# A change to a kernel

A Trainium2 kernel in raw Bass. Each change is traced through the code before it is run; then its result is given, and at the end why.

## The inputs

From the reference program:

~~~python
kernel_name = 'mk_conv_seq_d2_conv_nchw256_r4_1c3e29'
~~~

The reference program's inputs, by name, type and shape:

~~~text
x: float32 [32, 64, 16, 16]
L0_conv_gamma: float32 [64]
L0_conv_beta: float32 [64]
L1_conv_tm1_w: float32 [4, 64, 3, 3]
L1_conv_tm1_b: float32 [4]
L1_conv_tr1_w: float32 [2, 64, 3, 3]
L1_conv_tr1_b: float32 [2]
L1_conv_dcn1_w: float32 [64, 64, 3, 3]
L1_conv_bn1_g: float32 [64]
L1_conv_bn1_b: float32 [64]
L1_conv_tm2_w: float32 [4, 64, 3, 3]
L1_conv_tm2_b: float32 [4]
L1_conv_tr2_w: float32 [2, 64, 3, 3]
L1_conv_tr2_b: float32 [2]
L1_conv_dcn2_w: float32 [64, 64, 3, 3]
L1_conv_bn2_g: float32 [64]
L1_conv_bn2_b: float32 [64]
~~~

## The kernel

This version passes the check below. Parts that the changes do not touch are left out, as marked.

~~~python
from contextlib import ExitStack
from itertools import accumulate
import concourse.bass as bass
from concourse import mybir
F32 = mybir.dt.float32
F16 = mybir.dt.float16
U32 = mybir.dt.uint32
ALU = mybir.AluOpType
ACT = mybir.ActivationFunctionType
P = 128
B, C, H, W = 32, 64, 16, 16
HW = H * W
PAIRS = B // 2
TAPS = 9
HALVES = HW // P
ROWS_PER_CHUNK = P // W
PH, PW = H + 2, W + 2
OFFS = 6
TILE_COLS = 32
TAP_ROWS = 2 * OFFS
ROW_STEP = 10
TAP_ROW = [4 + k for k in range(TAPS)]
CENTRE = TAPS // 2
WC_COLS = (TAPS - 1) * TAP_ROWS + TILE_COLS
# ... lines 25 to 31 left out
JOINS = [slice(sum(JOIN_PAIRS[:j]), sum(JOIN_PAIRS[:j + 1])) for j in range(len(JOIN_PAIRS))]
BLOCK_TAPS = 3
BLOCKS = TAPS // BLOCK_TAPS
ACT_TAPS = 2
ROW_CODES, COL_CODES, COARSE, REST = slice(0, 8), slice(8, 24), slice(24, 28), slice(28, 32)
FEATS = 32
BLOCK_ROWS = BLOCK_TAPS * FEATS
BLOCK_COLS = BLOCK_TAPS * C
SLOTS = 4
SLICES = HW // C
SLICE_BLOCKS = BLOCKS * SLICES
SPOTS = SLICE_BLOCKS * BLOCK_TAPS
PLACES = 4 * SPOTS
SLICE_PLACES = PLACES // SLICES
PLACE_SCALE = 32.0
# ... lines 47 to 57 stand in the diff
CODES = 16
CONST16_COLS = 3 * P + CODES
def wait(eng, sem, value):
    if isinstance(value, int) and value <= 0:
        return
    eng.wait_ge(sem, value)
# ... lines 64 to 71 left out
def program(nc, x, consts, consts16, conv_w, conv_b, dcn_w, vecs, out):
    x_dram = x.rearrange("(t i) c h w -> (i c) t (h w)", i=2)
    out_dram = out.rearrange("(t i) c h w -> (i c) t (h w)", i=2)
    with ExitStack() as ctx:
# ... lines 76 to 79 left out
        def sem(name):
            return ctx.enter_context(nc.semaphore(name))
        xs = sb("xs", [P, PAIRS, HW])
        raw = sb("raw", [P, PAIRS, HW])
        cst = sb("cst", [P, CONST_COLS])
        cst16 = sb("cst16", [P, CONST16_COLS], F16)
        wc = sb("wc", [P, 2, WC_COLS + C])
        bc = sb("bc", [P, 2])
# ... lines 88 to 91 left out
        xpad = [sb(f"xpad{i}", [P, PH, PW]) for i in range(2)]
        conv_sb = sb("conv_sb", [P, HW])
        moved = sb("moved", [P, HW])
        place = sb("place", [P, SPOTS, 2, 2])
        near = sb("near", [P, SPOTS, 2, 2], F16)
        dist = sb("dist", [P, SPOTS, 2, 2])
        row_sign = sb("row_sign", [P, SPOTS, 2], F16)
        flags = sb("flags", [P, SPOTS, 2, CODES], F16)
        col_code = sb("col_code", [P, SPOTS, 8], F16)
        row_weight = sb("row_weight", [P, SPOTS, 2])
        corner = sb("corner", [P, SPOTS, 4])
        feats = sb("feats", [P, SLICE_BLOCKS, SLOTS, FEATS], F16)
        feat_rows = sb("feat_rows", [P, 2, SLICE_BLOCKS, P], F16)
        minus2 = sb("minus2", [P, 1])
        S = sb("S", [P, 2, HALVES, BLOCK_TAPS, 2 * HW])
        Z = sb("Z", [P, 2, 2, HALVES, BLOCK_COLS])
# ... lines 108 to 121 left out
        scale0 = sb("scale0", [P, PAIRS])
        shift0 = sb("shift0", [P, PAIRS])
# ... lines 124 to 131 left out
        bscale = sb("bscale", [P, 2])
        bshift = sb("bshift", [P, 2])
        build_ps = ps("build_ps", [P, BLOCK_TAPS, 512])
        z_ps = ps("z_ps", [P, 2, 512])
        acc_ps = ps("acc_ps", [P, 2, 512])
        side_ps = ps("side_ps", [P, 2, HW])
        ident = cst[:, CONSTS["ident"][0]:CONSTS["ident"][1]]
# ... lines 139 to 145 stand in the diff
        evens = cst16[:, 3 * P:CONST16_COLS].rearrange("p (n e) -> p n e", e=2)
        iota = cst[:, CONSTS["iota"][0]:CONSTS["iota"][1]]
        taken = feats[:, :, 0:BLOCK_TAPS, :]
        place_ps = side_ps[:, 1, 0:PLACES].rearrange("p (n s k) -> p n s k", s=SLICES, k=4 * BLOCK_TAPS)
        halves = (slice(0, C), slice(C, P))
        xn = raw
        xn_t = S[:, 0, 0, :, :]
        x_in = [sem(f"x_in{i}") for i in range(X_CHUNKS)]
# ... lines 154 to 159 stand in the diff
        sums_ready = sem("sums_ready")
        rinv_step = sem("rinv_step")
        norms = sem("norms")
        setup_dve = sem("setup_dve")
        xn_by_act = sem("xn_by_act")
        xn_by_dve = sem("xn_by_dve")
        xn_turned = sem("xn_turned")
        xn_t_ready = sem("xn_t_ready")
        gram_step = sem("gram_step")
# ... lines 169 to 174 stand in the diff
        pe_gate = sem("pe_gate")
        conv_done = sem("conv_done")
        conv_copied = sem("conv_copied")
        shifted_by_sp = sem("shifted_by_sp")
# ... lines 179 to 182 left out
        feat_step = sem("feat_step")
# ... lines 184 to 186 left out
        rows_by_dve = sem("rows_by_dve")
# ... lines 188 to 202 left out
        bn_ready = sem("bn_ready")
        residual = sem("residual")
        joined = sem("joined")
        rectified = sem("rectified")
        stored = sem("stored")
        block = ctx.enter_context(nc.Block())
        def by_taps(T, layer):
# ... lines 210 to 216 stand in the diff
                rows = slice(TAP_ROW[k], TAP_ROW[k] + (TAP_ROWS - 1) * ROW_STEP + 1, ROW_STEP)
                eng.dma_start(moved[rows, max(0, -by):HW - max(0, by)],
                              conv_sb[rows, max(0, by):HW + min(0, by)]).then_inc(shifted, 16)
        @block.sync
        def _(sp):
            for g in range(X_CHUNKS):
                chunk = slice(g * CHUNK_PAIRS, (g + 1) * CHUNK_PAIRS)
                sp.dma_start(xs[:, chunk, :], x_dram[:, chunk, :]).then_inc(x_in[g], 16)
                if g == 0:
                    sp.dma_start(ident, consts[:, 0:CONSTS["fold"][0]]).then_inc(ident_in, 16)
            sp.wait_ge(x_in[X_CHUNKS - 2], 16)
            sp.dma_start(cst[:, CONSTS["fold"][0]:CONST_COLS], consts[:, CONSTS["fold"][0]:CONST_COLS]).then_inc(consts_in, 16)
            sp.dma_start(cst16[:, :], consts16).then_inc(consts16_in, 16)
            def shift(T, layer, after_places=False):
                sp.wait_ge(masked, by_taps(T, layer))
                sp.sem_inc(turn_gate, 1)
                if after_places:
                    sp.wait_ge(places_done, T)
                move_taps(sp, SP_TAPS, shifted_by_sp)
            def turn_feats(T, parity):
                sp.wait_ge(feat_step, FEAT_OPS * (T + 1))
                sp.sem_inc(turn_gate, 1)
                wait(sp, built, BLOCKS * (T - 1))
                sp.sem_inc(turn_gate, 1)
# ... lines 241 to 246 stand in the diff
                turn_feats(first + 1, 1)
                def body(T, parity, index):
                    if index is None or index < PAIRS - 3:
                        shift(T + 3, layer, index == 0)
# ... lines 251 to 254 left out
            for j, pairs in enumerate(JOINS):
                sp.wait_ge(rectified, j + 1)
                sp.dma_start(out_dram[:, pairs, :], raw[:, pairs, :]).then_inc(stored, 16)
            sp.wait_ge(stored, 16 * len(JOINS))
        @block.gpsimd
        def _(pool):
            pool.memset(bc[:, :], 0.0).then_inc(cleared, 1)
            pool.memset(bc_centre[:, :], 0.0).then_inc(cleared, 1)
            pool.memset(pick[:, :], 0.0).then_inc(cleared, 1)
            pool.memset(xpad[0][:, :, :], 0.0).then_inc(cleared, 1)
            pool.memset(xpad[1][:, :, :], 0.0).then_inc(cleared, 1)
            pool.memset(minus2[:, :], -2.0).then_inc(cleared, 1)
            pool.memset(moved[:, :], 0.0).then_inc(cleared, 1)
            pool.memset(feats[:, :, :, :].rearrange("p n j f -> p (n j f)"), 0.0).then_inc(cleared, 1)
            pool.wait_ge(cleared, 2)
            pool.dma_start(wc[:, :, :], conv_w).then_inc(weights_in, 16)
            for i in range(2):
                rows = slice(i * C, (i + 1) * C)
                pool.dma_start(vec[rows, :], vecs).then_inc(weights_in, 16)
                at = TAP_ROW[CENTRE] + i * OFFS * ROW_STEP
                pool.dma_start(bc_centre[at:at + (OFFS - 1) * ROW_STEP + 1:ROW_STEP, :], conv_b).then_inc(weights_in, 16)
                pool.dma_start(bc[i * OFFS:(i + 1) * OFFS, :], conv_b).then_inc(weights_in, 16)
            pool.wait_ge(x_in[X_CHUNKS - 2], 16)
            for i in range(2):
                rows = slice(i * C, (i + 1) * C)
                pool.dma_start(wz[rows, :, 0, :], dcn_w).then_inc(weights_in, 16)
# ... lines 281 to 283 left out
            act_cols, dve_cols = slice(0, ACT_TAPS * C), slice(ACT_TAPS * C, BLOCK_COLS)
            for layer in range(2):
                pool.tensor_copy(by_block[:, layer, 1, :, act_cols], by_block[:, layer, 0, :, act_cols]).then_inc(wz_ready, 1)
                pool.tensor_scalar(by_block[:, layer, 1, :, dve_cols], by_block[:, layer, 0, :, dve_cols], -1.0, None,
                                   ALU.mult).then_inc(wz_ready, 1)
            def shift(T, layer, after_places=False):
                pool.wait_ge(conv_copied, T + 1)
                pool.sem_inc(mask_gate, 1)
                columns = conv_sb[:, :].rearrange("p (h w) -> p h w", w=W)[:, :, 0:W:W - 1]
                pool.tensor_tensor(columns, columns, edges.unsqueeze(1).broadcast_to([P, H, 2]), ALU.mult).then_inc(masked, 1)
                pool.wait_ge(masked, by_taps(T, layer))
                pool.sem_inc(mask_gate, 1)
                if after_places:
                    pool.wait_ge(places_done, T)
# ... lines 298 to 303 stand in the diff
                                 xpad[parity][:, 1:H + 1, 1:W + 1]).then_inc(flattened, 1)
            for layer in range(2):
                first = PAIRS * layer
                if layer == 1:
                    pool.wait_ge(padded, PAIRS)
                    for t in range(PAIRS):
                        pool.tensor_scalar(xs[:, t, :], xs[:, t, :], scale0[:, t:t + 1], shift0[:, t:t + 1],
                                           ALU.mult, ALU.add).then_inc(residual, 1)
# ... lines 312 to 324 left out
        def _(act):
# ... lines 326 to 330 left out
            def norm(g):
                chunk = slice(g * CHUNK_PAIRS, (g + 1) * CHUNK_PAIRS)
# ... lines 333 to 335 left out
            for g in range(X_CHUNKS - 1):
                act.wait_ge(rinv_step, 2 * (g + 1))
                for t in (g * CHUNK_PAIRS + 2, g * CHUNK_PAIRS + 3):
                    act.activation(xn[:, t, :], xs[:, t, :], ACT.Copy, scale=rinv[:, t:t + 1]).then_inc(xn_by_act, 1)
                norm(g + 1)
                copy_turned(2 * g)
                copy_turned(2 * g + 1)
            copy_turned(PAIRS // 2 - 2)
# ... lines 344 to 362 stand in the diff
                if after_shift:
                    wait(act, shifted_by_sp, 16 * len(SP_TAPS) * by_taps(T - 1, layer))
                    wait(act, shifted_by_pool, 16 * len(POOL_TAPS) * by_taps(T - 1, layer))
                else:
                    wait(act, places_done, T)
                act.activation(conv_sb[:, :], side_ps[:, 0, :], ACT.Identity,
                               bias=bc_centre[:, layer:layer + 1]).then_inc(conv_copied, 1)
            def copy_Z(T, parity, b):
                wait(act, z_done, BLOCKS * T + b + 1)
                act.activation(Z[:, (parity + b) % 2, :, :, :].rearrange("p i h c -> p i (h c)"),
                               z_ps[:, :, 0:HALVES * BLOCK_COLS], ACT.Copy).then_inc(z_copied, 1)
            def rectify(T, parity, b, halves_now=(0, 1)):
                wait(act, built, BLOCKS * T + b + 1)
                for half in halves_now:
                    act.activation(S[:, (parity + b) % 2, half, 0:ACT_TAPS, :], build_ps[:, 0:ACT_TAPS, :], ACT.Relu,
                                   bias=minus2[:, :], scale=1.0 if half == 0 else -1.0).then_inc(S_by_act, 1)
            def keep_sums(T):
                wait(act, sampled, BLOCKS * (T + 1))
                wait(act, raw_ready, T)
                act.activation(lower_sums[:, :], acc_ps[:, 1, 0:HW], ACT.Copy).then_inc(lower_kept, 1)
            def rectify_first_half(T):
                wait(act, built, BLOCKS * T + 1)
                for j, ready in ((0, first_tap), (1, S_by_act)):
                    act.activation(S[:, 0, 0, j, :], build_ps[:, j, :], ACT.Relu, bias=minus2[:, :]).then_inc(ready, 1)
            for layer in range(2):
                first = PAIRS * layer
                if layer == 0:
                    act.wait_ge(norm0_ready, 1)
                    act.wait_ge(cleared, 8)
                    act.wait_ge(weights_in, 16 * 9)
                else:
# ... lines 394 to 408 stand in the diff
                rectify(first, 0, 0, (1,))
                pad(first + 3, 1, 3, layer)
                def body(T, parity, index):
                    last = index == PAIRS - 1
                    if index is None or 1 < index < PAIRS - 3:
                        pad(T + 3, 1 - parity, T + 3 - first, layer)
# ... lines 415 to 418 left out
                    rectify(T, parity, 1)
                    if index == 0:
                        copy_Z(T, parity, 2)
                        pad(T + 4, parity, T + 4 - first, layer)
# ... lines 423 to 442 left out
        def _(pe):
            pe.wait_ge(ident_in, 16)
            def keep_busy(count):
                for n in range(count):
                    pe.matmul(build_ps[:, BLOCK_TAPS - 1, 0:P], ident, ident, start=True, stop=True, skip_group_check=True)
            keep_busy(10)
            def turn(j):
# ... lines 450 to 455 left out
                for i in range(2):
                    for h in range(HALVES):
                        q = 2 * i + h
                        mm = pe.transpose(build_ps[:, j % 2, q * P:(q + 1) * P],
                                          xn[:, 2 * j + i, h * P:(h + 1) * P], ident)
                mm.then_inc(xn_turned, 1)
            def gram(j):
                pe.wait_ge(xn_t_ready, j + 1)
                for q in range(4):
                    for i in range(2):
                        at = q * P + i * C
                        slab = xn_t[:, j % 2, at:at + C]
                        mm = pe.matmul(acc_ps[i * C:(i + 1) * C, 0, 0:C], slab, slab, start=(j == 0 and q == 0),
                                       stop=(j == PAIRS // 2 - 1 and q == 3))
                mm.then_inc(gram_step, 1)
# ... lines 471 to 477 left out
            pe.matmul(side_ps[:, 0, 0:C], fold, gram_sb[:, :], start=True, stop=True).then_inc(gram_step, 1)
            keep_busy(6)
            pe.wait_ge(setup_dve, 8)
            pe.transpose(side_ps[:, 1, 0:P], pick[:, :], ident).then_inc(gram_step, 1)
            pe.wait_ge(setup_dve, 9)
# ... lines 483 to 489 stand in the diff
            def conv(T, parity, layer):
                wait(pe, padded, T + 1)
                wait(pe, feat_step, FEAT_OPS * (T - 1) + 1)
                for k in range(TAPS):
                    dy, dx = k // 3, k % 3
                    for g in range(4) if k == TAPS - 1 else (k % 4,):
                        rows = (slice(g * H // 4, (g + 1) * H // 4) if k == TAPS - 1 else slice(0, H))
                        mm = pe.matmul(side_ps[32 * g:32 * g + 32, 0, rows.start * W:rows.stop * W], wc[:, layer, k * TAP_ROWS:k * TAP_ROWS + TILE_COLS],
                                       xpad[parity][:, rows.start + dy:rows.stop + dy, dx:dx + W],
                                       start=(k < 4), stop=(k == TAPS - 1), skip_group_check=True)
                mm.then_inc(conv_done, 1)
            def conv_taps(T, parity, layer, places_read):
                wait(pe, padded, T + 1)
                wait(pe, feat_step, FEAT_OPS * places_read + 1)
                pe.sem_inc(pe_gate, 1)
                for i in range(2):
                    mm = pe.matmul(side_ps[halves[i], 0, :], wc[halves[i], layer, WC_COLS:WC_COLS + C],
                                   xpad[parity][halves[i], 1:H + 1, 1:W + 1], start=True, stop=True)
                mm.then_inc(conv_done, 1)
            def places_of_taps(T, layer):
                wait(pe, shifted_by_sp, 16 * len(SP_TAPS) * by_taps(T, layer))
                wait(pe, shifted_by_pool, 16 * len(POOL_TAPS) * by_taps(T, layer))
                pe.sem_inc(pe_gate, 1)
                for n in range(SLICES):
                    for i in range(2):
                        mm = pe.matmul(place_ps[halves[i], :, n, :], moved[halves[i], n * C:(n + 1) * C],
                                       combine_taps[halves[i], :], start=True, stop=True)
# ... lines 517 to 542 stand in the diff
                    wait(pe, S_by_dve, HALVES * (BLOCKS * T + b))
                    pe.sem_inc(pe_gate, 1)
                for n in products:
                    j, r, c = ((0, 0, 1), (2, 1, 0), (1, 0, 1), (1, 1, 0), (0, 0, 0), (2, 1, 1))[n]
                    mm = pe.matmul(build_ps[halves[c], j, :], masks[j % 2][halves[r], halves[c]],
                                   feat_rows[halves[r], parity, b * SLICES:(b + 1) * SLICES, :], start=True, stop=True)
                if products[-1] == 5:
# ... lines 550 to 556 stand in the diff
                pe.sem_inc(pe_gate, 1)
                for h in range(HALVES):
                    for i in range(2):
                        for c in range(2):
                            pixels = slice(h * P + c * C, h * P + (c + 1) * C)
                            mm = pe.matmul(z_ps[halves[c], i, h * BLOCK_COLS:(h + 1) * BLOCK_COLS],
                                           xflat[parity][halves[i], pixels],
                                           wz[halves[i], layer, h, b * BLOCK_COLS:(b + 1) * BLOCK_COLS], start=True, stop=True)
                mm.then_inc(z_done, 1)
            def sample(T, parity, b, products=range(6), first_taps=0):
                done = BLOCKS * T + b
# ... lines 568 to 573 left out
                for n in products:
# ... lines 575 to 577 left out
                    elif n in (0, 4) or n == 1 and first_taps:
                        wait(pe, S_by_act, HALVES * done + half + 1)
                    elif j == ACT_TAPS:
                        wait(pe, S_by_dve, HALVES * done + half + 1)
                    if n in (0, 2, 3, 4) or n == 1 and first_taps:
                        pe.sem_inc(pe_gate, 1)
                    for g in range(2):
                        for i in range(2):
                            mm = pe.matmul(acc_ps[halves[i], g, 0:HW], Z[halves[g], slot, i, half, j * C:(j + 1) * C],
                                           S[halves[g], slot, half, j, :].rearrange(by_image, i=2, q=C)[:, i], start=(b == 0 and n == 0),
                                           stop=(b == BLOCKS - 1 and n == 5))
                if products[-1] == 5:
# ... lines 590 to 608 stand in the diff
                    weigh(T, 0, 2, layer, True)
                    conv_taps(T + 3, 1, layer, T + 1)
                    sample(T, 0, 1, range(4))
                    build(T, 0, 2, layer, True)
                    sample(T, 0, 1, range(4, 6))
                    wait(pe, conv_copied, T + 4)
# ... lines 615 to 641 left out
                    sample(T, parity, 2)
                for_pairs(pe, first, body)
                if layer == 0:
                    keep_busy(4)
# ... lines 646 to 652 stand in the diff
                chunk = slice(g * CHUNK_PAIRS, (g + 1) * CHUNK_PAIRS)
                if part == 0:
                    dve.wait_ge(norms, g + 1)
                    dve.tensor_scalar(rinv[:, chunk], rinv[:, chunk], 1e-12, None, ALU.max).then_inc(rinv_step, 1)
                elif part == 1:
                    dve.wait_ge(rinv_step, 2 * g + 1)
                    dve.reciprocal(rinv[:, chunk], rinv[:, chunk]).then_inc(rinv_step, 1)
                else:
                    dve.wait_ge(rinv_step, 2 * g + 2)
                    for t in ((chunk.start + part - 2,) if g < X_CHUNKS - 1 else
                              (chunk.start + 2 * part - 4, chunk.start + 2 * part - 3)):
                        dve.tensor_scalar(xn[:, t, :], xs[:, t, :], rinv[:, t:t + 1], None, ALU.mult).then_inc(xn_by_dve, 1)
            for g in range(X_CHUNKS):
                chunk = slice(g * CHUNK_PAIRS, (g + 1) * CHUNK_PAIRS)
                dve.wait_ge(x_in[g], 16)
                for n in range(CHUNK_PAIRS):
                    ins = dve.bn_stats(bstats[:, chunk.start + n, :], xs[:, chunk.start + n, :])
                    if n == CHUNK_PAIRS - 1:
                        ins.then_inc(stat_step, 1)
# ... lines 672 to 675 left out
                dve.tensor_tensor(squares[:, chunk, :], parts[:, :, :, 1], parts[:, :, :, 1], ALU.mult).then_inc(stat_step, 1)
                dve.wait_ge(stat_step, 4 * g + 2)
                dve.scalar_tensor_tensor(out=squares[:, chunk, :], in0=squares[:, chunk, :], scalar=HW / 2.0,
                                         in1=parts[:, :, :, 2], op0=ALU.mult, op1=ALU.add).then_inc(stat_step, 1)
# ... lines 680 to 700 left out
            for i in range(2):
                rows = slice(i * C, (i + 1) * C)
# ... lines 703 to 708 left out
            dve.tensor_scalar(gmean[:, 1, :], side_ps[:, 0, PAIRS:2 * PAIRS], 1.0 / (GROUP * HW), None,
                              ALU.mult).then_inc(setup_dve, 1)
            dve.wait_ge(setup_dve, 10)
            dve.tensor_tensor(gvar[:, :], gmean[:, 0, :], gmean[:, 0, :], ALU.mult).then_inc(setup_dve, 1)
            dve.wait_ge(setup_dve, 11)
            dve.scalar_tensor_tensor(out=gvar[:, :], in0=gmean[:, 1, :], scalar=EPS, in1=gvar[:, :],
                                     op0=ALU.add, op1=ALU.subtract).then_inc(setup_dve, 1)
# ... lines 716 to 719 left out
            dve.tensor_scalar(scale0[:, :], gstd[:, :], vec[:, 0:1], None, ALU.mult).then_inc(setup_dve, 1)
            dve.tensor_tensor(shift0[:, :], gmean[:, 0, :], gstd[:, :], ALU.mult).then_inc(setup_dve, 1)
            dve.wait_ge(setup_dve, 15)
            dve.tensor_scalar(shift0[:, :], shift0[:, :], vec[:, 0:1], vec[:, 1:2], ALU.mult, ALU.add).then_inc(norm0_ready, 1)
            def features(T, ops, layer, conv_ahead=False):
                done = FEAT_OPS * T
                in_line = "p t a e -> p (t a e)"
                by_axis = "p t a e -> p (t a) e"
                by_slot = "p (m j) f -> p m j f"
                for op in ops:
                    if op > 1:
                        dve.wait_ge(feat_step, done + FEAT_OP_NEEDS[op])
                    if op == 1:
# ... lines 733 to 768 stand in the diff
                            wait(dve, first_turned, BLOCKS * (layer + 1))
                        else:
                            wait(dve, feats_turned, turned(T - 1, layer))
# ... lines 772 to 790 stand in the diff
                wait(dve, built, BLOCKS * T + b + 1)
                slot = (parity + b) % 2
                dve.tensor_scalar(S[:, slot, 0, ACT_TAPS, :], build_ps[:, ACT_TAPS, :], -2.0, 0.0,
                                  ALU.add, ALU.max).then_inc(S_by_dve, 1)
                dve.tensor_scalar(S[:, slot, 1, ACT_TAPS, :], build_ps[:, ACT_TAPS, :], 2.0, 0.0,
                                  ALU.add, ALU.min).then_inc(S_by_dve, 1)
            def keep_sums(T, t):
                wait(dve, sampled, BLOCKS * (T + 1))
                dve.tensor_copy(raw[:, t, :], acc_ps[:, 0, 0:HW]).then_inc(upper_kept, 1)
                wait(dve, upper_kept, T + 1)
                wait(dve, lower_kept, T + 1)
                dve.tensor_tensor(raw[:, t, :], raw[:, t, :], lower_sums[:, :], ALU.add).then_inc(raw_ready, 1)
            def statistics(T, t):
                wait(dve, raw_ready, T + 1)
                dve.bn_stats(bstats[:, t, :], raw[:, t, :]).then_inc(stats_ready, 1)
            dve.wait_ge(consts16_in, 16)
            dve.wait_ge(cleared, 8)
            for layer in range(2):
# ... lines 809 to 822 stand in the diff
                    if index != 0:
                        keep_sums(T - 1, T - 1 - first)
                    rectify(T, parity, 1)
                    if index == 0:
                        rectify(T, parity, 2)
                        features(T + 2, FIRST_OPS, layer, True)
                        rectify(T + 1, 1 - parity, 0)
                        features(T + 2, NEXT_OPS, layer)
                        return
                    statistics(T - 1, T - 1 - first)
                    if has_second:
                        features(T + 2, FIRST_OPS, layer, index == 1)
                    rectify(T, parity, 2)
# ... lines 836 to 846 left out
                dve.scalar_tensor_tensor(out=mean_off[:, :], in0=side_ps[:, 1, 0:1], scalar=-0.5, in1=bmv[:, 0:1],
                                         op0=ALU.mult, op1=ALU.add).then_inc(bn_dve, 1)
                dve.tensor_scalar(half_var[:, :], side_ps[:, 1, 1:2], 0.5, EPS, ALU.mult, ALU.add).then_inc(bn_dve, 1)
                dve.tensor_scalar(minus_mean[:, :], side_ps[:, 1, 0:1], -0.5, None, ALU.mult).then_inc(bn_dve, 1)
                dve.wait_ge(bn_dve, done + 3)
                dve.scalar_tensor_tensor(out=batch_var[:, :], in0=mean_off[:, :], scalar=mean_off[:, :],
                                         in1=half_var[:, :], op0=ALU.mult, op1=ALU.add).then_inc(bn_dve, 1)
# ... lines 854 to 856 left out
                dve.tensor_scalar(bscale[:, layer:layer + 1], rstd[:, :], vec[:, 2 * layer + 2:2 * layer + 3], None,
                                  ALU.mult).then_inc(bn_dve, 1)
                dve.wait_ge(bn_dve, done + 7)
                dve.scalar_tensor_tensor(out=bshift[:, layer:layer + 1], in0=bscale[:, layer:layer + 1],
                                         scalar=minus_mean[:, :], in1=vec[:, 2 * layer + 3:2 * layer + 4],
                                         op0=ALU.mult, op1=ALU.add).then_inc(bn_ready, 1)
            dve.wait_ge(bn_ready, 2)
            for pairs in JOINS:
                dve.wait_ge(residual, pairs.stop)
                dve.scalar_tensor_tensor(out=raw[:, pairs, :], in0=raw[:, pairs, :], scalar=bscale[:, 1:2],
                                         in1=xs[:, pairs, :], op0=ALU.mult, op1=ALU.add).then_inc(joined, 1)
# ... lines 868 to 874 stand in the diff
    put("fold", part[:, None] % C == part[None, :] % C)
    taps = np.arange(TAPS).reshape(BLOCKS, BLOCK_TAPS, 1)
    sums = np.zeros((OFFS, BLOCKS, BLOCK_TAPS, 2, 2), np.float32)
# ... lines 878 to 881 left out
    sums = PLACE_SCALE * sums.reshape(OFFS, SLICE_PLACES)
    combine = np.zeros((P, 2, SLICE_PLACES), np.float32)
    by_tap = np.zeros((P, SLICE_PLACES), np.float32)
    for i in range(2):
        for tile in range(P // TILE_COLS):
            row = tile * TILE_COLS + i * OFFS
            combine[row:row + OFFS, i] = sums
        for row in TAP_ROW:
# ... lines 890 to 903 stand in the diff
        if k % 3 != 1:
            edges[row:row + TAP_ROWS * ROW_STEP:ROW_STEP, 0 if k % 3 == 2 else 1] = 0
    put("edges", edges)
    c16 = np.zeros((P, CONST16_COLS), np.float16)
    c16[:, 2 * P:3 * P] = np.eye(P)
    c16[:, 3 * P:] = np.repeat(2.0 * PLACE_SCALE * np.arange(8), 2)
    row, col = part // W, part % W
    m = np.zeros((FEATS, P), np.float32)
# ... lines 912 to 925 left out
def kernel(**inputs):
# ... lines 927 to 930 left out
    consts, consts16 = shape_constants()
# ... lines 932 to 954 left out
~~~

## The check

Each version is built for the chip and then run in the instruction-level simulator with its race detector on. The run must end, and the outputs must be finite and agree with the reference within bounds. A version can fail by a data race, a semaphore race, a deadlock, NaN or inf, wrong values, a read of memory that it has not written, or a refusal by the build. The simulator fills memory that was never written with NaN and refuses most reads of bytes that still belong to an earlier tile.

## Change 1, to the kernel above

~~~diff
--- before.py
+++ after.py
@@ -47,11 +47,12 @@
 ROUND_TO_EVEN_PLACE = PLACE_SCALE * 1.5 * 2.0 ** 24
 ROUND_TO_QUARTER = 1.5 * 2.0 ** 21
 WEIGHT_UNIT = 2.0 / PLACE_SCALE ** 2
-FEAT_OPS = 16
-FEAT_OP_NEEDS = {2: 1, 3: 2, 4: 3, 5: 3, 6: 3, 7: 4, 8: 7, 9: 6, 10: 8, 11: 6, 12: 10, 13: 9, 14: 9, 15: 12, 16: 15}
-FIRST_OPS, NEXT_OPS = range(1, 9), range(9, FEAT_OPS + 1)
+FEAT_OPS = 15
+FEAT_OP_NEEDS = {2: 1, 3: 2, 4: 2, 5: 2, 6: 3, 7: 6, 8: 5, 9: 7, 10: 5, 11: 9, 12: 8, 13: 8, 14: 11, 15: 14}
+FIRST_OPS, NEXT_OPS = range(1, 8), range(8, FEAT_OPS + 1)
+PIXEL_ROWS = (slice(0, 3), slice(P - 3, P))
 BN_OPS = 7
-CONST_SIZES = dict(ident=P, fold=P, combine=2 * SLICE_PLACES, combine_taps=SLICE_PLACES, grid=PLACES, iota=C, edges=2)
+CONST_SIZES = dict(ident=P, fold=P, combine=2 * SLICE_PLACES, combine_taps=SLICE_PLACES, combine_pixels=SLICE_PLACES, iota=C, edges=2)
 CONST_ENDS = list(accumulate(CONST_SIZES.values()))
 CONSTS = {name: (end - size, end) for (name, size), end in zip(CONST_SIZES.items(), CONST_ENDS)}
 CONST_COLS = CONST_ENDS[-1]
@@ -139,7 +140,7 @@
         fold = cst[:, CONSTS["fold"][0]:CONSTS["fold"][1]]
         combine = cst[:, CONSTS["combine"][0]:CONSTS["combine"][1]]
         combine_taps = cst[:, CONSTS["combine_taps"][0]:CONSTS["combine_taps"][1]]
-        grid = cst[:, CONSTS["grid"][0]:CONSTS["grid"][1]]
+        combine_pixels = cst[:, CONSTS["combine_pixels"][0]:CONSTS["combine_pixels"][1]]
         edges = cst[:, CONSTS["edges"][0]:CONSTS["edges"][1]]
         masks = [cst16[:, 0:P], cst16[:, P:2 * P]]
         ident16 = cst16[:, 2 * P:3 * P]
@@ -154,6 +155,7 @@
         ident_in = sem("ident_in")
         consts_in = sem("consts_in")
         consts16_in = sem("consts16_in")
+        pixels_in = sem("pixels_in")
         weights_in = sem("weights_in")
         cleared = sem("cleared")
         stat_step = sem("stat_step")
@@ -169,6 +171,9 @@
         gstd_ready = sem("gstd_ready")
         norm0_ready = sem("norm0_ready")
         padded = sem("padded")
+        scaled = sem("scaled")
+        padded_by_dve = sem("padded_by_dve")
+        conv_half = sem("conv_half")
         flattened = sem("flattened")
         pool_gate = sem("pool_gate")
         turn_gate = sem("turn_gate")
@@ -210,7 +215,9 @@
             return T - 1 - 2 * layer
         def turned(T, layer):
             return 16 * (T - layer)
-        turned_ps = (acc_ps[:, 0, :], acc_ps[:, 1, :], z_ps[:, 0, :])
+        turned_ps = ((acc_ps[:, 0, 0:2 * P], acc_ps[:, 1, 0:2 * P]),
+                     (z_ps[:, 1, 0:2 * P], z_ps[:, 1, 2 * P:4 * P]),
+                     (z_ps[:, 0, 0:2 * P], z_ps[:, 0, 2 * P:4 * P]))
         def move_taps(eng, taps, shifted):
             for k in taps:
                 by = (k // 3 - 1) * W + k % 3 - 1
@@ -241,6 +248,8 @@
                 sp.dma_start_transpose(feat_rows[:, parity, :, :],
                                        feats[:, :, :, :].rearrange("p n j f -> p (n j f)")).then_inc(feats_turned, 16)
             sp.wait_ge(cleared, 8)
+            for rows in PIXEL_ROWS:
+                sp.dma_start(moved[rows, :], consts[rows, CONST_COLS:CONST_COLS + HW]).then_inc(pixels_in, 16)
             for layer in range(2):
                 first = PAIRS * layer
                 shift(first + 2, layer)
@@ -298,6 +307,7 @@
                 move_taps(pool, POOL_TAPS, shifted_by_pool)
             def flatten(T, parity):
                 wait(pool, padded, T + 1)
+                pool.wait_ge(padded_by_dve, T // PAIRS + 1)
                 wait(pool, z_done, BLOCKS * (T - 1))
                 pool.sem_inc(pool_gate, 1)
                 pool.tensor_copy(xflat[parity][:, :].rearrange("p (h w) -> p h w", w=W),
@@ -344,19 +354,24 @@
             copy_turned(PAIRS // 2 - 1)
             act.wait_ge(setup_dve, 12)
             act.activation(gstd[:, :], gvar[:, :], ACT.Sqrt).then_inc(gstd_ready, 1)
-            def pad(T, parity, t, layer):
+            def pad(T, parity, t, layer, lines=H):
                 wait(act, conv_done, T - 1)
                 wait(act, flattened, T - 1)
-                inner = xpad[parity][:, 1:H + 1, 1:W + 1]
+                inner = xpad[parity][:, 1:lines + 1, 1:W + 1]
                 if layer == 0:
-                    act.activation(inner, xs[:, t, :].rearrange("p (h w) -> p h w", w=W), ACT.Identity,
+                    act.activation(inner, xs[:, t, 0:lines * W].rearrange("p (h w) -> p h w", w=W), ACT.Identity,
                                    bias=shift0[:, bass.ds(t, 1)], scale=scale0[:, bass.ds(t, 1)]).then_inc(padded, 1)
                 else:
-                    act.activation(inner, raw[:, t, :].rearrange("p (h w) -> p h w", w=W), ACT.Relu,
+                    act.activation(inner, raw[:, t, 0:lines * W].rearrange("p (h w) -> p h w", w=W), ACT.Relu,
                                    bias=bshift[:, 0:1], scale=bscale[:, 0:1]).then_inc(padded, 1)
-            def copy_conv(T, layer):
+            def copy_conv(T, layer, by_halves=False):
                 wait(act, conv_done, T + 1)
                 wait(act, places_done, T)
+                if by_halves:
+                    for n, copied in ((0, conv_half), (1, conv_copied)):
+                        act.activation(conv_sb[:, n * P:(n + 1) * P], side_ps[:, 0, n * P:(n + 1) * P], ACT.Identity,
+                                       bias=bc[:, layer:layer + 1]).then_inc(copied, 1)
+                    return
                 act.activation(conv_sb[:, :], side_ps[:, 0, :], ACT.Identity, bias=bc[:, layer:layer + 1]).then_inc(conv_copied, 1)
             def copy_taps(T, layer, after_shift=False):
                 wait(act, conv_done, T + 1)
@@ -394,15 +409,15 @@
                     act.wait_ge(bn_dve, 5)
                     act.activation(batch_std[:, :], batch_var[:, :], ACT.Sqrt).then_inc(bn_std, 1)
                     act.wait_ge(bn_ready, 1)
-                pad(first, 0, 0, layer)
+                pad(first, 0, 0, layer, H // 2)
                 pad(first + 1, 1, 1, layer)
-                copy_conv(first, layer)
+                copy_conv(first, layer, True)
                 copy_Z(first, 0, 0)
                 copy_conv(first + 1, layer)
                 pad(first + 2, 0, 2, layer)
                 copy_Z(first, 0, 1)
                 act.wait_ge(first_turned, BLOCKS * layer + 1)
-                act.activation(feat_rows[:, 0, 0:4, :].rearrange("p n q -> p (n q)"), turned_ps[0],
+                act.activation(feat_rows[:, 0, 0:2, :].rearrange("p n q -> p (n q)"), turned_ps[0][0],
                                ACT.Copy).then_inc(rows_by_act, 1)
                 rectify_first_half(first)
                 copy_taps(first + 2, layer)
@@ -483,7 +498,7 @@
             pe.wait_ge(sums_ready, X_CHUNKS)
             pe.matmul(side_ps[:, 0, 0:2 * PAIRS], pick_t[:, :], sums[:, :, :].rearrange("p a t -> p (a t)"),
                       start=True, stop=True).then_inc(gram_step, 1)
-            keep_busy(9)
+            keep_busy(7)
             pe.wait_ge(weights_in, 16 * 9)
             pe.wait_ge(wz_ready, 4)
             pe.wait_ge(consts16_in, 16)
@@ -517,26 +532,39 @@
                 mm.then_inc(places_done, 1)
             def turn_first(T, layer, b):
                 wait(pe, feat_step, FEAT_OPS * (T + 1))
-                if b < 2:
+                if b == 0:
                     wait(pe, raw_ready, T)
                 else:
                     wait(pe, z_copied, BLOCKS * T + 2)
                 for n in range(4):
-                    mm = pe.matmul(turned_ps[b][:, n * P:(n + 1) * P],
+                    mm = pe.matmul(turned_ps[b][n // 2][:, n % 2 * P:(n % 2 + 1) * P],
                                    feats[:, 4 * b + n, :, :].rearrange("p j f -> p (j f)"), ident16, start=True, stop=True)
                 mm.then_inc(first_turned, 1)
-            def places(T):
-                wait(pe, conv_copied, T + 1)
+            def places_of_pixels(T):
+                wait(pe, feat_step, FEAT_OPS * (T - 1) + 1)
+                pe.sem_inc(pe_gate, 1)
                 for n in range(SLICES):
                     for i in range(2):
+                        pe.matmul(place_ps[halves[i], :, n, :], moved[halves[i], n * C:(n + 1) * C],
+                                  combine_pixels[halves[i], :], start=True, stop=False, skip_group_check=True)
+            def places(T, conv_halves=0):
+                if conv_halves:
+                    wait(pe, conv_half, conv_halves)
+                else:
+                    wait(pe, conv_copied, T + 1)
+                for n in range(SLICES):
+                    if conv_halves and n == SLICES // 2:
+                        wait(pe, conv_copied, T + 1)
+                    for i in range(2):
                         mm = pe.matmul(place_ps[halves[i], :, n, :], conv_sb[:, n * C:(n + 1) * C],
-                                       combine[:, i * SLICE_PLACES:(i + 1) * SLICE_PLACES], start=True, stop=True)
+                                       combine[:, i * SLICE_PLACES:(i + 1) * SLICE_PLACES], start=False, stop=True,
+                                       skip_group_check=True)
                 mm.then_inc(places_done, 1)
             def build(T, parity, b, layer, is_first=False, products=range(6)):
                 if products[0] == 0:
                     if is_first:
                         wait(pe, rows_by_act, layer + 1)
-                        wait(pe, rows_by_dve, 2 * layer + b)
+                        wait(pe, rows_by_dve, 3 * layer + b + 1)
                     elif b == 0:
                         wait(pe, feats_turned, turned(T, layer))
                     wait(pe, S_by_act, HALVES * (BLOCKS * T + b))
@@ -550,7 +578,7 @@
                     mm.then_inc(built, 1)
             def weigh(T, parity, b, layer, is_first=False):
                 if is_first and b == BLOCKS - 1:
-                    wait(pe, rows_by_dve, 2 * (layer + 1))
+                    wait(pe, rows_by_dve, 3 * (layer + 1))
                 if b == 0:
                     wait(pe, flattened, T + 1)
                 wait(pe, z_copied, BLOCKS * T + b)
@@ -590,19 +618,26 @@
                     mm.then_inc(sampled, 1)
             for layer in range(2):
                 first = PAIRS * layer
+                if layer == 0:
+                    pe.wait_ge(norm0_ready, 1)
+                    pe.wait_ge(pixels_in, 16 * len(PIXEL_ROWS))
+                else:
+                    pe.wait_ge(bn_ready, 1)
+                places_of_pixels(first)
+                wait(pe, padded_by_dve, layer + 1)
                 conv(first, 0, layer)
-                places(first)
+                places(first, layer + 1)
                 weigh(first, 0, 0, layer)
+                places_of_pixels(first + 1)
                 conv(first + 1, 1, layer)
                 places(first + 1)
                 weigh(first, 0, 1, layer)
                 turn_first(first, layer, 0)
-                turn_first(first, layer, 1)
                 build(first, 0, 0, layer, True)
                 conv_taps(first + 2, 0, layer, first + 1)
+                turn_first(first, layer, 1)
                 turn_first(first, layer, 2)
                 def first_pair(T):
-                    wait(pe, rows_by_dve, 2 * layer + 1)
                     sample(T, 0, 0, range(4), layer + 1)
                     build(T, 0, 1, layer, True)
                     sample(T, 0, 0, range(4, 6))
@@ -646,7 +681,7 @@
                 pe.wait_ge(bn_dve, BN_OPS * layer + 1)
                 pe.matmul(side_ps[:, 1, 0:2], fold, bmv[:, :], start=True, stop=True).then_inc(bn_folded, 1)
                 if layer == 0:
-                    keep_busy(8)
+                    keep_busy(6)
         @block.vector
         def _(dve):
             def normalise(g, part):
@@ -733,36 +768,34 @@
                         dve.wait_ge(places_done, T + 1)
                         if conv_ahead:
                             dve.wait_ge(conv_copied, T + 2)
-                        ins = dve.tensor_tensor(place[:, :, :, :].rearrange(in_line), side_ps[:, 1, 0:PLACES], grid, ALU.add)
+                        ins = dve.tensor_scalar(place[:, :, :, :].rearrange(in_line), side_ps[:, 1, 0:PLACES],
+                                                -2 * PLACE_SCALE, H * PLACE_SCALE, ALU.max, ALU.min)
                     elif op == 2:
-                        ins = dve.tensor_scalar(place[:, :, :, :], place[:, :, :, :], -2 * PLACE_SCALE, H * PLACE_SCALE,
-                                                ALU.max, ALU.min)
-                    elif op == 3:
                         ins = dve.tensor_scalar(near[:, :, :, :], place[:, :, :, :], ROUND_TO_EVEN_PLACE,
                                                 -ROUND_TO_EVEN_PLACE, ALU.add, ALU.add)
-                    elif op == 4:
+                    elif op == 3:
                         ins = dve.tensor_tensor(dist[:, :, :, :].rearrange(in_line), place[:, :, :, :].rearrange(in_line),
                                                 near[:, :, :, :].rearrange(in_line), ALU.subtract)
-                    elif op == 5:
+                    elif op == 4:
                         ins = dve.tensor_scalar(row_sign[:, :, :], near[:, :, 0, :], ROWS_PER_CHUNK * PLACE_SCALE, 0.5,
                                                 ALU.is_lt, ALU.subtract)
-                    elif op == 6:
+                    elif op == 5:
                         ins = dve.tensor_tensor(flags[:, :, :, :].rearrange("p t a (n e) -> p (t a) n e", e=2),
                                                 near[:, :, :, :].rearrange(by_axis).unsqueeze(2)
                                                 .broadcast_to([P, 2 * SPOTS, 8, 2]),
                                                 evens.unsqueeze(1).broadcast_to([P, 2 * SPOTS, 8, 2]), ALU.is_equal)
-                    elif op == 7:
+                    elif op == 6:
                         ins = dve.scalar_tensor_tensor(out=dist[:, :, :, :], in0=dist[:, :, :, :], scalar=-1.0,
                                                        in1=dist[:, :, :, :], op0=ALU.mult, op1=ALU.max)
+                    elif op == 7:
+                        ins = dve.tensor_tensor(row_weight[:, :, :], dist[:, :, 0, :], row_sign[:, :, ::-1], ALU.mult)
                     elif op == 8:
-                        ins = dve.tensor_tensor(row_weight[:, :, :], dist[:, :, 0, :], row_sign[:, :, ::-1], ALU.mult)
+                        ins = dve.tensor_tensor(col_code[:, :, :], flags[:, :, 1, 0:8], flags[:, :, 1, 8:16], ALU.subtract)
                     elif op == 9:
-                        ins = dve.tensor_tensor(col_code[:, :, :], flags[:, :, 1, 0:8], flags[:, :, 1, 8:16], ALU.subtract)
-                    elif op == 10:
                         ins = dve.tensor_tensor(corner[:, :, :].rearrange("p t (a b) -> p t a b", a=2),
                                                 row_weight[:, :, :].unsqueeze(3).broadcast_to([P, SPOTS, 2, 2]),
                                                 dist[:, :, 1, :].unsqueeze(2).broadcast_to([P, SPOTS, 2, 2]), ALU.mult)
-                    elif op == 11:
+                    elif op == 10:
                         if isinstance(T, int) and T == layer * PAIRS:
                             wait(dve, feats_turned, turned(T - 1, 0) if layer else 0)
                         elif isinstance(T, int) and T == layer * PAIRS + 1:
@@ -772,19 +805,19 @@
                         ins = dve.tensor_tensor(taken[:, :, :, ROW_CODES],
                                                 flags[:, :, 0, 0:8].rearrange(by_slot, j=BLOCK_TAPS),
                                                 flags[:, :, 0, 8:16].rearrange(by_slot, j=BLOCK_TAPS), ALU.subtract)
-                    elif op == 12:
+                    elif op == 11:
                         ins = dve.tensor_scalar(taken[:, :, :, COARSE], corner[:, :, :].rearrange(by_slot, j=BLOCK_TAPS),
                                                 ROUND_TO_QUARTER, -ROUND_TO_QUARTER, ALU.add, ALU.add)
-                    elif op in (13, 14):
-                        a = op - 13
+                    elif op in (12, 13):
+                        a = op - 12
                         at = COL_CODES.start + 8 * a
                         ins = dve.tensor_tensor(taken[:, :, :, at:at + 8], col_code[:, :, :].rearrange(by_slot, j=BLOCK_TAPS),
                                                 row_sign[:, :, a:a + 1].rearrange(by_slot, j=BLOCK_TAPS)
                                                 .broadcast_to([P, SLICE_BLOCKS, BLOCK_TAPS, 8]), ALU.mult)
-                    elif op == 15:
+                    elif op == 14:
                         ins = dve.tensor_tensor(taken[:, :, :, REST], corner[:, :, :].rearrange(by_slot, j=BLOCK_TAPS),
                                                 taken[:, :, :, COARSE], ALU.subtract)
-                    elif op == 16:
+                    elif op == 15:
                         ins = dve.tensor_copy(feats[:, :, SLOTS - 1, :], feats[:, :, 1, :])
                     ins.then_inc(feat_step, 1)
             def rectify(T, parity, b):
@@ -809,14 +842,35 @@
                 first = PAIRS * layer
                 def copy_rows(b):
                     dve.wait_ge(first_turned, BLOCKS * layer + b + 1)
-                    dve.tensor_copy(feat_rows[:, 0, 4 * b:4 * b + 4, :].rearrange("p n q -> p (n q)"),
-                                    turned_ps[b]).then_inc(rows_by_dve, 1)
+                    if b == 0:
+                        dve.tensor_copy(feat_rows[:, 0, 2:4, :].rearrange("p n q -> p (n q)"),
+                                        turned_ps[0][1]).then_inc(rows_by_dve, 1)
+                    else:
+                        dve.tensor_copy(feat_rows[:, 0, 4 * b:4 * b + 4, :].rearrange("p n q -> p (n q)"),
+                                        z_ps[:, BLOCKS - 1 - b, :]).then_inc(rows_by_dve, 1)
+                lower = xpad[0][:, 1 + H // 2:H + 1, 1:W + 1]
+                lines = slice(HW // 2, HW)
+                if layer == 0:
+                    dve.wait_ge(norm0_ready, 1)
+                    dve.wait_ge(cleared, 8)
+                    dve.tensor_scalar(lower, xs[:, 0, lines].rearrange("p (h w) -> p h w", w=W), scale0[:, 0:1],
+                                      shift0[:, 0:1], ALU.mult, ALU.add).then_inc(padded_by_dve, 1)
+                else:
+                    dve.wait_ge(bn_ready, 1)
+                    dve.wait_ge(conv_done, first - 1)
+                    dve.wait_ge(flattened, first - 1)
+                    dve.tensor_scalar(lower, raw[:, 0, lines].rearrange("p (h w) -> p h w", w=W), bscale[:, 0:1],
+                                      bshift[:, 0:1], ALU.mult, ALU.add).then_inc(scaled, 1)
+                    dve.wait_ge(scaled, 1)
+                    dve.tensor_scalar(lower, lower, 0.0, None, ALU.max).then_inc(padded_by_dve, 1)
                 features(first, range(1, FEAT_OPS + 1), layer)
-                features(first + 1, range(1, 5), layer)
+                features(first + 1, range(1, 2), layer)
+                copy_rows(0)
+                features(first + 1, range(2, 4), layer)
+                rectify(first, 0, 0)
                 copy_rows(1)
-                rectify(first, 0, 0)
                 copy_rows(2)
-                features(first + 1, range(5, FEAT_OPS + 1), layer)
+                features(first + 1, range(4, FEAT_OPS + 1), layer)
                 def body(T, parity, index):
                     last = index == PAIRS - 1
                     has_second = index is None or index < PAIRS - 2
@@ -868,7 +922,7 @@
 def shape_constants():
     import numpy as np
     part = np.arange(P)
-    c = np.zeros((P, CONST_COLS), np.float32)
+    c = np.zeros((P, CONST_COLS + HW), np.float32)
     def put(name, a):
         c[:, CONSTS[name][0]:CONSTS[name][1]] = a
     put("ident", np.eye(P))
@@ -890,14 +944,17 @@
             at = row + i * OFFS * ROW_STEP
             by_tap[at:at + OFFS * ROW_STEP:ROW_STEP] = sums
     put("combine", combine.reshape(P, -1))
-    put("combine_taps", by_tap)
-    grid = np.zeros((P, BLOCKS, SLICES, BLOCK_TAPS, 2, 2), np.float32)
-    for n in range(SLICES):
-        pixel = n * C + part % C
-        grid[:, :, n, :, 0, :] = (pixel // W)[:, None, None, None]
-        grid[:, :, n, :, 1, :] = (pixel % W)[:, None, None, None]
-    grid[:, :, :, :, :, 1] -= 1
-    put("grid", PLACE_SCALE * grid.reshape(P, -1))
+    pixel = np.arange(HW)
+    of_pixel = np.zeros((3, BLOCKS, BLOCK_TAPS, 2, 2), np.float32)
+    of_pixel[0, :, :, 0, :] = 1
+    of_pixel[1, :, :, 1, :] = 1
+    of_pixel[2, :, :, :, 1] = -1
+    by_pixel = np.zeros((P, SLICE_PLACES), np.float32)
+    for rows in PIXEL_ROWS:
+        by_pixel[rows] = PLACE_SCALE * of_pixel.reshape(3, SLICE_PLACES)
+        c[rows, CONST_COLS:] = pixel // W, pixel % W, np.ones(HW)
+    put("combine_taps", by_tap + by_pixel)
+    put("combine_pixels", by_pixel)
     put("iota", np.arange(C))
     edges = np.ones((P, 2), np.float32)
     for k, row in enumerate(TAP_ROW):
~~~

### Trace

1. Hunks in order.
- Constants: `FEAT_OPS` 16 to 15, needs renumbered, `PIXEL_ROWS` added, `grid` replaced by `combine_pixels` (144 columns to 36).
- New semaphores: `pixels_in`, `scaled`, `padded_by_dve`, `conv_half`.
- `turned_ps`: now pairs of 256-column views in `acc_ps` and `z_ps`.
- SP: two DMAs load rows 0-2 and 125-127 of `moved`. Pool `flatten` gains a wait.
- ACT: `pad` takes `lines`; `copy_conv` takes `by_halves`; the first-row copy covers blocks 0:2.
- PE: `turn_first` views and waits; new `places_of_pixels`; `places` uses start=False and may start on `conv_half`; `rows_by_dve` counts change; prologue reordered.
- DVE: the grid add is gone, so the clamp reads PSUM; three `copy_rows`; the lower half of `xpad[0]` is written by DVE.
- Host: constants widened by HW columns, with pixel rows.

2. Constants. SLICE_BLOCKS = 3*4 = 12, SPOTS = 36, PLACES = 144, SLICE_PLACES = 36. `of_pixel` is (3,3,3,2,2) = 108 values, which reshapes to (3,36). `c[rows, CONST_COLS:]` takes three rows of 256. The allocation of the DRAM tensor is left out and is not judged. Both shapes fit.

3. Renumbering. Old ops 1 and 2 merge, so old need 2 becomes 1. Old op 7 needed 4 (dist); new op 6 needs 3, which is dist. Old op 8 needed 7; new op 7 needs 6. Old op 12 needed 10; new op 11 needs 9, corner. Old op 16 needed 15; new op 15 needs 14. The merged op has a single PSUM input and writes SBUF, which is legal on DVE.

4. Do the pixel rows collide with taps in `moved`? Tap rows run from 4 to 12+110 = 122, so 0-2 and 125-127 are free. The memset precedes the DMAs through `sp.wait_ge(cleared, 8)`. PE waits `pixels_in` >= 16*2 = 32, the full count of both DMAs. Each 64-row half holds one copy. These bytes are written before the first read.

5. Can tap DMAs change `moved` while `places_of_pixels(first + 1)` reads it? The first move of a layer needs the masked `conv_sb` of first+2. That needs `conv_taps(first + 2)`, later on the in-order PE stream. The gate closes this one.

6. DVE padding, layer 1: `conv_done` >= 15 and `flattened` >= 15 cover T = 14, the last user of parity 0. The scale signals `scaled`, and the in-place max waits on it. PE waits `padded_by_dve` >= 2, Pool >= 16//16+1 = 2. ACT writes lines 1-8 and DVE lines 9-16 of `xpad[0]`, which are disjoint.

7. Row turning. Block 0 goes to columns 0:256 of both `acc_ps` banks: ACT reads bank 0 and DVE reads bank 1, apart. Block 1 goes to `z_ps[:, 1]`, block 2 to `z_ps[:, 0]`, matching `z_ps[:, BLOCKS - 1 - b, :]`. Both wait for `z_copied` BLOCKS*T+2, so copy_Z 0 and 1 are finished. `weigh(b=2)` waits `rows_by_dve` 3*(layer+1). Builds wait 1, 2, 3 in layer 0 and 4, 5, 6 in layer 1. Each count matches the number of copies.

8. Is there a cycle? `conv_taps(first + 2)` needs op 1 of first+1, which DVE issues before `copy_rows(0)`. `build(first, 0, 0)` needs `copy_rows(0)`, issued before DVE's `rectify(first, 0, 0)`. `copy_rows(1)` needs `turn_first(…, 1)`, which needs no later DVE work. The prologue moves forward.

9. Next, `copy_conv(first, layer, True)`. ACT reads `side_ps[:, 0, 0:128]` and signals `conv_half`, then reads `side_ps[:, 0, 128:256]` and signals `conv_copied`. PE in `places(first, layer + 1)` waits only `conv_half` >= 1, then for n = 0 and 1 writes `place_ps[halves[i], :, n, :]`, inside `side_ps[:, 1, 0:144]`.
Are the two in different banks? `side_ps` is [P, 2, 256] fp32 = 2048 bytes. With `build_ps` 3 banks, `z_ps` 2 and `acc_ps` 2, it takes the one remaining bank of 8. So index 0 and index 1 share that bank.

10. Does anything order ACT's second read with PE's first writes? `wait(pe, conv_copied, T + 1)` comes only at n == 2. ACT's `wait(act, places_done, T)` is 0 for T = 0 and covers only earlier pairs for T = 16. So the second activation, reading all 128 partitions, is unordered with four matmuls that write both halves of the same bank. The Trainium skill's PSUM page says a TensorE write and a ScalarE read in one bank and quadrant at once collide even at disjoint columns. The previous `places` waited for `conv_copied` T+1 before any write. Other waits here keep the same rule, such as `conv_ahead`, where DVE holds its read of index 1 until ACT has copied index 0. This is an open bank conflict, in the first pair of layer 0.

11. Does the pixel sum survive until `places` adds to it? `places_of_pixels` issues start=True for n = 0..3. By the Trainium skill's PSUM page, such a matmul clears the written bits of the whole 2 KiB bank over its quadrants. After n = 3 only slice 3 has its bits set. Then `conv(first, 0, layer)` issues start=(k<4) with k = 0..3 on quadrants 0..3 of the same bank, clearing the rest. `places` with start=False finds clear bits and overwrites.
The pixel term is therefore lost for pairs first and first+1. Their positions become only offsets plus tap shifts, and the features are wrong. `skip_group_check=True` only silences the group check. This is a second fault: finite but wrong values, certain on every schedule.

12. Other order on the side bank: `places_of_pixels(first + 1)` waits `feat_step` FEAT_OPS*first+1, so DVE's read of place T = first is over. `conv_copied` for first was met inside `places(first)`. In layer 1 `bn_ready` closes the read of the BN sums, and in layer 0 `norm0_ready` closes the setup reads. Only the half copy stands open. Steady-state `places_of_taps` uses one start=True matmul per region with `by_pixel` folded in, so it needs no earlier bits.

13. Ranking. The bank conflict of step 10 is met during the first pair's prologue: ACT goes straight from the first half to the second while PE wakes on that half's signal. The lost pixel term of step 11 is certain too, but would show only when outputs are compared. The forecast is a race stop on the side bank, with wrong values next if the detector let it by.

Verdict before the run: it fails with a data race (chance of passing: 7 in 100).

### Result

The version failed with a data race.

~~~text
PsumBankConflict: PSUM bank conflict (core 0): PE WRITE(side_ps) and the earlier Activation READ(side_ps) both use PSUM bank 7, partitions 0-31, and nothing orders them: the earlier instruction is Activation instruction #23 and engine PE is only synchronized with Activation instructions through #22.
Prior Instruction I-935 : ACT Activation out=[dt.float32@conv_sb_set+128:[[256, 128], [1, 128]]] in=[dt.float32@side_ps_set+128:[[512, 128], [1, 128]], dt.float32@bc_set:[[2, 128], [1, 1]], 1, 0] func=ActivationFunctionType.Identity  update:S[conv_copied]++1
Current Instruction I-1646 :  PE Matmult wait:S[conv_half]>=1 out=[dt.float32@side_ps_set+256:[[512, 64], [48, 3], [1, 12]]] in=[dt.float32@cst_set+256:[[466, 128], [1, 36]], dt.float32@conv_sb_set:[[256, 128], [1, 64]]] start_tensor_calc=False stop_tensor_calc=True tile_size=(128, 64) tile_position=(0, 0) 
~~~

## Trying a fix

Steps 9 and 10: PE's `place_ps` matmul, waiting only `conv_half` >= 1, meets Activation #23, the `side_ps` +128 read, in bank 7. Writes must wait `conv_copied`. Step 11's cleared bits are mended too: each pixel product must sit directly before its `start=False` partner.

~~~diff
--- before.py
+++ after.py
@@ -541,20 +541,12 @@
                                    feats[:, 4 * b + n, :, :].rearrange("p j f -> p (j f)"), ident16, start=True, stop=True)
                 mm.then_inc(first_turned, 1)
-            def places_of_pixels(T):
-                wait(pe, feat_step, FEAT_OPS * (T - 1) + 1)
-                pe.sem_inc(pe_gate, 1)
+            def places(T, conv_halves=0):
+                if conv_halves:
+                    wait(pe, conv_half, conv_halves)
+                wait(pe, conv_copied, T + 1)
                 for n in range(SLICES):
                     for i in range(2):
                         pe.matmul(place_ps[halves[i], :, n, :], moved[halves[i], n * C:(n + 1) * C],
                                   combine_pixels[halves[i], :], start=True, stop=False, skip_group_check=True)
-            def places(T, conv_halves=0):
-                if conv_halves:
-                    wait(pe, conv_half, conv_halves)
-                else:
-                    wait(pe, conv_copied, T + 1)
-                for n in range(SLICES):
-                    if conv_halves and n == SLICES // 2:
-                        wait(pe, conv_copied, T + 1)
-                    for i in range(2):
                         mm = pe.matmul(place_ps[halves[i], :, n, :], conv_sb[:, n * C:(n + 1) * C],
                                        combine[:, i * SLICE_PLACES:(i + 1) * SLICE_PLACES], start=False, stop=True,
@@ -624,10 +616,8 @@
                 else:
                     pe.wait_ge(bn_ready, 1)
-                places_of_pixels(first)
                 wait(pe, padded_by_dve, layer + 1)
                 conv(first, 0, layer)
                 places(first, layer + 1)
                 weigh(first, 0, 0, layer)
-                places_of_pixels(first + 1)
                 conv(first + 1, 1, layer)
                 places(first + 1)
~~~

ACT has finished both reads before PE writes a place, and each pixel product is added to before another start=True clears its quadrants. `conv` already waits the `feat_step` count of the removed function, and `moved` is still read before `conv_taps(first + 2)`. No new cycle arises. The main risk is a further fault in the reordered prologue or in left-out lines, hidden until now by the early stop. Chance of passing: 77 in 100.

The patched version passed the check.

The pass confirms that no bank conflict is left and that the values agree; it settles nothing about the chip. The bank conflict is cured by waiting `conv_copied` in full. That gives up the half-copy overlap, so `conv_half` orders nothing further. The early pixel products are given up for step 11's fault, not for the bank conflict; the rest of the change stays. "must sit directly before its `start=False` partner" is too strong: after `conv`, one clear per half, at n = 0, would also keep the sums. Step 11's loss was never run alone.

## Why change 1 failed

The deciding rule is in the message and on the Trainium skill's PSUM page: two engines may not use one bank and quadrant at once, even at disjoint columns. In the starting kernel `wait(pe, conv_copied, T + 1)` stood before every write of `places`, so ACT's read of `side_ps[:, 0, :]` was over. That page reports an error status and mostly wrong data for the reader, so on a chip ACT's copy would likely come out wrong where the two overlap (not run).

The trace in hindsight. The forecast was right. Step 10 decided it, resting on step 9's bank count, and the message names the same ACT read and PE write.

Step 11's second fault did not show in the failing run, which stopped earlier. Its reasoning holds by the PSUM page. The patched version does not have it: `conv` is over before the pixel products start, and each is added to before the next `start=True` in its half. Both faults were mended in one patch, so its pass does not show what values the failing version would give.

To carry over. When a copy out of PSUM is split so that a matmul may start after the first part, check whether the matmul's output shares a bank with the part still being read; and when a sum is opened early with `start=True`, check every later `start=True` in that bank before the sum is closed.
